# A change to a kernel

A Trainium2 kernel in Tile. Each change is traced through the code before it is run; then its result is given, and at the end why.

## The inputs

From the reference program:

~~~python
kernel_name = 'mk_adj_preln_d2_adj_512_cae5a0'
def setup_inputs(seed: int = 0):
    np.random.seed(seed)
    _w = jnp.asarray
    def _rec_inputs():
        import jax
        import jax.numpy as jnp
        _gk = jax.random.key(seed)
        x = -0.0002928 + 1 * jax.random.normal(jax.random.fold_in(_gk, 1), (4096, 512), jnp.float32)
        _w = (1.0 + jnp.arange(4096, dtype=jnp.float32)) ** -0.5
        _w = _w / _w.mean()
        _pij = jnp.clip(0.000976562 * _w[:, None] * _w[None, :], 0.0, 1.0)
        _a = jax.random.uniform(jax.random.fold_in(_gk, 2), (4096, 4096)) < _pij
        _af = _a.astype(jnp.float32)
        adj = _af
        return x, adj
    x, adj = _rec_inputs()
    def _L0_gnn_setup():
        import jax, jax.numpy as jnp
        import numpy as np
        N = 8192
        D_IN = 512
        D_OUT = 512
        NEG_BIG = -9000000000000000.0
        key = jax.random.key(seed)
        kx, ka, kw, kb, kn, ke = jax.random.split(key, 6)
        x = jax.random.normal(kx, (N, D_IN), dtype=jnp.float32)
        adj = (jax.random.uniform(ka, (N, N)) > 0.9).astype(jnp.float32)
        stdv = 1.0 / np.sqrt(D_OUT)
        weight = jax.random.uniform(kw, (D_IN, D_OUT), minval=-stdv, maxval=stdv, dtype=jnp.float32)
        bias = jax.random.uniform(kb, (D_OUT,), minval=-stdv, maxval=stdv, dtype=jnp.float32)
        node_w = jax.random.uniform(kn, (D_IN, 1), minval=-1.0, maxval=1.0, dtype=jnp.float32)
        stdv_e = 1.0 / np.sqrt(D_IN)
        edge_w = jax.random.uniform(ke, (D_IN, D_IN), minval=-stdv_e, maxval=stdv_e, dtype=jnp.float32)
        return {'x': x, 'adj': adj, 'weight': weight, 'bias': bias, 'node_w': node_w, 'edge_w': edge_w}
    _L0_gnn_all = _L0_gnn_setup()
    _L0_gnn_in = {k: v for k, v in _L0_gnn_all.items() if k in ('weight', 'bias', 'node_w', 'edge_w', )}
    del _L0_gnn_all
    def _L1_gnn_setup():
        import jax, jax.numpy as jnp
        import numpy as np
        N, IN_DIM, H, D = (4096, 512, 8, 64)
        NEG = -1000000000.0
        key = jax.random.key(seed)
        k1, k2, k3, k4, k5, k6 = jax.random.split(key, 6)
        data = jax.random.normal(k1, (N, IN_DIM), dtype=jnp.float32)
        r = jax.random.uniform(k2, (N, N), dtype=jnp.float32)
        connectivity = jnp.where(r < 0.05, 0.0, NEG).astype(jnp.float32)
        lim_w = float(np.sqrt(6.0 / (IN_DIM + H * D)))
        W = jax.random.uniform(k3, (H * D, IN_DIM), jnp.float32, -lim_w, lim_w)
        b = jnp.zeros((H * D,), jnp.float32)
        lim_p = float(np.sqrt(6.0 / (H * D + 1)))
        src_proj = jax.random.uniform(k4, (1, H, D), jnp.float32, -lim_p, lim_p)
        trg_proj = jax.random.uniform(k5, (1, H, D), jnp.float32, -lim_p, lim_p)
        return {'data': data, 'connectivity': connectivity, 'W': W, 'b': b, 'src_proj': src_proj, 'trg_proj': trg_proj}
    _L1_gnn_all = _L1_gnn_setup()
    _L1_gnn_in = {k: v for k, v in _L1_gnn_all.items() if k in ('W', 'b', 'src_proj', 'trg_proj', )}
    del _L1_gnn_all
    return {
        "x": x,
        "adj": adj,
        "L0_gnn_weight": _L0_gnn_in["weight"],
        "L0_gnn_bias": _L0_gnn_in["bias"],
        "L0_gnn_node_w": _L0_gnn_in["node_w"],
        "L0_gnn_edge_w": _L0_gnn_in["edge_w"],
        "L1_gnn_W": _L1_gnn_in["W"],
        "L1_gnn_b": _L1_gnn_in["b"],
        "L1_gnn_src_proj": _L1_gnn_in["src_proj"],
        "L1_gnn_trg_proj": _L1_gnn_in["trg_proj"],
    }
~~~

## The kernel

This version passes the check below.

~~~python
from contextlib import ExitStack
import concourse.bass as bass
import concourse.tile as tile
from concourse import bass_isa, mybir
from concourse._compat import with_exitstack
from concourse.masks import make_identity
FP = mybir.dt.float32
AF = mybir.ActivationFunctionType
ALU = mybir.AluOpType
AX = mybir.AxisListType
PSUM = bass.MemoryType.PSUM
DRAM = bass.MemoryType.DRAM
P = 128
NEG_BIG = -9000000000000000.0
EPS = 1e-5
SLOPE = 0.01
def row_bcast(ap, n, offset=0):
    return bass.AP(tensor=ap.tensor, offset=ap.offset + offset, ap=[[0, P], [1, n]])
@with_exitstack
def kernel_body(
    ctx: ExitStack,
    tc: tile.TileContext,
    x: bass.AP,
    adj: bass.AP,
    adj_t: bass.AP,
    weight: bass.AP,
    bias: bass.AP,
    node_w: bass.AP,
    edge_w: bass.AP,
    w1t: bass.AP,
    b1: bass.AP,
    src_proj: bass.AP,
    trg_proj: bass.AP,
    out: bass.AP,
):
    nc = tc.nc
    N, F = x.shape
    H, D = 8, 64
    HG = 4
    NT = N // P
    KC = F // P
    BL = 512
    NB = N // BL
    TB = BL // P
    const = ctx.enter_context(tc.tile_pool(name="const", bufs=1))
    dram = ctx.enter_context(tc.tile_pool(name="dram", bufs=1, space=DRAM))
    ident = const.tile([P, P], FP, name="ident")
    make_identity(nc, ident)
    eps = const.tile([P, 1], FP, name="eps")
    nc.vector.memset(eps, EPS)
    x1 = dram.tile([N, F], FP, name="x1")
    z_d = dram.tile([H * NT, P], FP, name="z_d")
    def relu_layernorm(h, xt, pool):
        st = pool.tile([P, 6], FP, name="st")
        nc.vector.bn_stats(st, xt)
        mv = pool.tile([P, 2], FP, name="mv")
        nc.vector.bn_aggr(mv, st)
        sd = pool.tile([P, 1], FP, name="sd")
        nc.scalar.activation(sd, mv[:, 1:2], AF.Sqrt, bias=eps)
        rs = pool.tile([P, 1], FP, name="rs")
        nc.vector.reciprocal(rs, sd)
        mr = pool.tile([P, 1], FP, name="mr")
        nc.vector.scalar_tensor_tensor(mr, mv[:, 0:1], -1.0, rs, op0=ALU.mult, op1=ALU.mult)
        nc.scalar.activation(h, xt, AF.Relu, bias=mr, scale=rs)
    e_d = dram.tile([N, N], FP, name="e_d")
    mx_d = dram.tile([NT, P], FP, name="mx_d")
    l0 = ExitStack()
    big = l0.enter_context(tc.tile_pool(name="l0", bufs=1))
    sup = big.tile([P, NT, F], FP, name="sup")
    na = big.tile([P, NT], FP, name="na")
    bias_b = big.tile([P, F], FP, name="bias_b")
    nc.scalar.dma_start(bias_b, row_bcast(bias, F))
    ones = big.tile([P, 1], FP, name="ones")
    nc.vector.memset(ones, 1.0)
    first = ExitStack()
    hep = first.enter_context(tc.tile_pool(name="het", bufs=1))
    he_t = hep.tile([P, KC, N], FP, name="he_t")
    with tc.tile_pool(name="w0", bufs=1) as wp, tc.tile_pool(name="a0", bufs=2) as ap_, tc.tile_pool(
        name="a0s", bufs=4
    ) as sp, tc.tile_pool(name="a0p", bufs=2, space=PSUM) as pp, tc.tile_pool(
        name="a0l", bufs=1, space=PSUM
    ) as lp:
        we = wp.tile([P, KC, F], FP, name="we")
        ws = wp.tile([P, KC, F], FP, name="ws")
        nw = wp.tile([P, KC], FP, name="nw")
        nc.scalar.dma_start(we, edge_w.rearrange("(k p) f -> p k f", p=P))
        nc.scalar.dma_start(ws, weight.rearrange("(k p) f -> p k f", p=P))
        nc.scalar.dma_start(nw, node_w)
        lg = lp.tile([P, NT], FP, name="lg")
        for b in range(NB):
            h_t = ap_.tile([P, KC, BL], FP, name="h_t")
            for j in range(TB):
                t = b * TB + j
                xt = sp.tile([P, F], FP, name="xt")
                nc.sync.dma_start(xt, x[t * P:(t + 1) * P, :])
                h = sp.tile([P, F], FP, name="h", bufs=2)
                relu_layernorm(h, xt, sp)
                pt = pp.tile([P, KC, P], FP, name="pt")
                for k in range(KC):
                    nc.tensor.transpose(pt[:, k, :], h[:, k * P:(k + 1) * P], ident)
                nc.vector.tensor_copy(h_t[:, :, j * P:(j + 1) * P], pt)
            for d in range(KC):
                pe = pp.tile([P, BL], FP, name="pe")
                for k in range(KC):
                    nc.tensor.matmul(pe, we[:, k, d * P:(d + 1) * P], h_t[:, k, :],
                                     start=(k == 0), stop=(k == KC - 1))
                nc.scalar.copy(he_t[:, d, b * BL:(b + 1) * BL], pe)
            for j in range(TB):
                t = b * TB + j
                ps = pp.tile([P, F], FP, name="ps")
                for k in range(KC):
                    nc.tensor.matmul(ps, h_t[:, k, j * P:(j + 1) * P], ws[:, k, :],
                                     start=(k == 0), stop=(k == KC - 1))
                for k in range(KC):
                    nc.tensor.matmul(lg[:, t:t + 1], h_t[:, k, j * P:(j + 1) * P], nw[:, k:k + 1],
                                     start=(k == 0), stop=(k == KC - 1))
                nc.vector.tensor_copy(sup[:, t, :], ps)
        m1 = sp.tile([P, 1], FP, name="m1")
        nc.vector.tensor_reduce(m1, lg, AX.X, ALU.max)
        m2 = sp.tile([P, 1], FP, name="m2")
        nc.gpsimd.partition_all_reduce(m2, m1, P, bass_isa.ReduceOp.max)
        m3 = sp.tile([P, 1], FP, name="m3")
        nc.vector.tensor_scalar(m3, m2, -1.0, None, ALU.mult)
        s1 = sp.tile([P, 1], FP, name="s1")
        nc.scalar.activation(na, lg, AF.Exp, bias=m3, accum_out=s1)
        s2 = sp.tile([P, 1], FP, name="s2")
        nc.gpsimd.partition_all_reduce(s2, s1, P, bass_isa.ReduceOp.add)
        s3 = sp.tile([P, 1], FP, name="s3")
        nc.vector.reciprocal(s3, s2)
        nc.vector.tensor_scalar(na, na, s3, None, ALU.mult)
    with tc.tile_pool(name="mx", bufs=1) as mxp, tc.tile_pool(name="b_a", bufs=6) as adjp, tc.tile_pool(
        name="b_e", bufs=4
    ) as esp, tc.tile_pool(name="b_m", bufs=2) as mkp, tc.tile_pool(name="b_s", bufs=2) as sp, tc.tile_pool(
        name="b_p", bufs=6, space=PSUM
    ) as p_e, tc.tile_pool(name="b_x", bufs=1, space=PSUM) as p_x:
        rm = mxp.tile([P, NT, NB], FP, name="rm")
        acc = mxp.tile([P, N], FP, name="acc")
        for i in range(NB):
            for j in range(i, NB):
                cols = slice(j * BL, (j + 1) * BL)
                for t in range(i * TB, (i + 1) * TB):
                    rows = slice(t * P, (t + 1) * P)
                    ar = adjp.tile([P, BL], FP, name="ar")
                    nc.sync.dma_start(ar, adj[rows, cols])
                    pe = p_e.tile([P, BL], FP, name="pe")
                    for k in range(KC):
                        nc.tensor.matmul(pe, he_t[:, k, rows], he_t[:, k, cols],
                                         start=(k == 0), stop=(k == KC - 1))
                    es = esp.tile([P, BL], FP, name="es")
                    nc.scalar.copy(es, pe)
                    nc.gpsimd.dma_start(e_d[rows, cols], es)
                    mk = mkp.tile([P, BL], FP, name="mk")
                    nc.vector.tensor_scalar(mk, ar, 0.0, NEG_BIG, ALU.is_le, ALU.mult)
                    nc.vector.tensor_tensor_reduce(mk, pe, mk, 1.0, NEG_BIG, ALU.add, ALU.max,
                                                   rm[:, t, j:j + 1])
                    if j > i:
                        ac = adjp.tile([P, BL], FP, name="ac")
                        nc.sync.dma_start(ac, adj_t[rows, cols])
                        mc = mkp.tile([P, BL], FP, name="mc")
                        nc.vector.tensor_scalar(mc, ac, 0.0, NEG_BIG, ALU.is_le, ALU.mult)
                        if t == 0:
                            nc.vector.tensor_tensor(acc[:, cols], pe, mc, ALU.add)
                        else:
                            nc.vector.tensor_tensor(mc, pe, mc, ALU.add)
                            nc.vector.tensor_tensor(acc[:, cols], acc[:, cols], mc, ALU.max)
            mx = sp.tile([P, TB], FP, name="mx")
            nc.vector.tensor_reduce(mx, rm[:, i * TB:(i + 1) * TB, i:NB], AX.X, ALU.max)
            if i > 0:
                pc = p_x.tile([P, TB, P], FP, name="pc")
                for j in range(TB):
                    t = i * TB + j
                    nc.tensor.transpose(pc[:, j, :], acc[:, t * P:(t + 1) * P], ident)
                cm = sp.tile([P, TB], FP, name="cm")
                nc.vector.tensor_reduce(cm, pc, AX.X, ALU.max)
                nc.vector.tensor_tensor(mx, mx, cm, ALU.max)
            pm = p_x.tile([TB, P], FP, name="pm")
            nc.tensor.transpose(pm, mx, ident)
            ms = sp.tile([TB, P], FP, name="ms")
            nc.vector.tensor_copy(ms, pm)
            nc.gpsimd.dma_start(mx_d[i * TB:(i + 1) * TB, :], ms)
    first.close()
    with tc.tile_pool(name="c_e", bufs=9) as etp, tc.tile_pool(name="c_b", bufs=4) as ebp, tc.tile_pool(
        name="c_a", bufs=12
    ) as adjp, tc.tile_pool(name="c_w", bufs=3) as wkp, tc.tile_pool(name="c_t", bufs=3) as atp, tc.tile_pool(
        name="c_m", bufs=2
    ) as mxp, tc.tile_pool(name="c_o", bufs=4) as iop, tc.tile_pool(name="c_s", bufs=2) as sp, tc.tile_pool(
        name="c_p", bufs=1, space=PSUM
    ) as p_o, tc.tile_pool(name="c_q", bufs=3, space=PSUM) as p_t, tc.tile_pool(
        name="c_r", bufs=1, space=PSUM
    ) as p_r, tc.manual_schedule():
        steps = [(b, m) for b in range(NB) for m in range(NT)]
        blk = {}
        src, aj, ex, at = {}, {}, {}, {}
        def rows_of(m):
            return slice(m * P, (m + 1) * P)
        def load(b, m):
            cols = slice(b * BL, (b + 1) * BL)
            if m == 0:
                mb = mxp.tile([P, BL], FP, name="mb")
                nc.gpsimd.dma_start(mb, row_bcast(mx_d, BL, b * BL))
                blk[b] = [mb, None, None, None]
            if m // TB <= b:
                et = etp.tile([P, BL], FP, name="et")
                nc.sync.dma_start(et, e_d[rows_of(m), cols])
                src[b, m] = et
            elif m % TB == 0:
                eb = ebp.tile([P, TB, BL], FP, name="eb")
                nc.sync.dma_start(eb, e_d[cols, m * P:m * P + BL].rearrange("(j p) f -> p j f", p=P))
                for i in range(TB):
                    src[b, m + i] = eb
            a = adjp.tile([P, BL], FP, name="a")
            nc.sync.dma_start(a, adj_t[rows_of(m), cols])
            aj[b, m] = a
        def turn(b, m):
            if m // TB > b:
                eb = src[b, m]
                pt = p_t.tile([P, BL], FP, name="pt")
                q = m % TB * P
                for j in range(TB):
                    nc.tensor.transpose(pt[:, j * P:(j + 1) * P], eb[:, j, q:q + P], ident)
                src[b, m] = pt
        def exps(b, m):
            mk = wkp.tile([P, BL], FP, name="mk")
            nc.vector.tensor_scalar(mk, aj[b, m], 0.0, NEG_BIG, ALU.is_le, ALU.mult)
            d = wkp.tile([P, BL], FP, name="d")
            nc.vector.tensor_tensor(d, src.pop((b, m)), blk[b][0], ALU.subtract)
            nc.vector.tensor_tensor(d, d, mk, ALU.add)
            e = wkp.tile([P, BL], FP, name="ex")
            nc.scalar.activation(e, d, AF.Exp)
            ex[b, m] = e
        def weigh(b, m):
            e = ex[b, m]
            w = atp.tile([P, BL], FP, name="at")
            nc.vector.tensor_tensor(w, e, aj.pop((b, m)), ALU.mult)
            at[b, m] = w
            if m == 0:
                return
            if m == 1:
                racc = mxp.tile([P, BL], FP, name="racc")
                blk[b][1] = racc
                nc.gpsimd.tensor_tensor(racc, ex.pop((b, 0)), e, ALU.add)
            else:
                racc = blk[b][1]
                nc.gpsimd.tensor_tensor(racc, racc, e, ALU.add)
            del ex[b, m]
        def gather(b, m):
            if m == 0:
                blk[b][2] = [p_o.tile([P, F], FP, name=f"po{j}") for j in range(TB)]
                blk[b][3] = []
                for j in range(TB):
                    xt = iop.tile([P, F], FP, name="xt")
                    nc.sync.dma_start(xt, x[rows_of(b * TB + j), :])
                    nc.gpsimd.tensor_tensor(xt, xt, bias_b, ALU.add)
                    blk[b][3].append(xt)
            mb, racc, po, xts = blk[b]
            last = m == NT - 1
            if last:
                rs = p_r.tile([P, TB], FP, name="rs")
                for j in range(TB):
                    nc.tensor.matmul(rs[:, j:j + 1], racc[:, j * P:(j + 1) * P], ones, start=True, stop=True)
                sc = sp.tile([P, TB], FP, name="sc")
                nc.vector.reciprocal(sc, rs)
                nc.vector.tensor_tensor(sc, sc, na[:, b * TB:(b + 1) * TB], ALU.mult)
            w = at.pop((b, m))
            for j in range(TB):
                nc.tensor.matmul(po[j], w[:, j * P:(j + 1) * P], sup[:, m, :], start=(m == 0), stop=last)
            if last:
                for j in range(TB):
                    ot = iop.tile([P, F], FP, name="ot")
                    nc.vector.scalar_tensor_tensor(ot, po[j], sc[:, j:j + 1], xts[j],
                                                   op0=ALU.mult, op1=ALU.add)
                    nc.gpsimd.dma_start(x1[rows_of(b * TB + j), :], ot)
        stages = ((load, 8), (turn, 3), (exps, 2), (weigh, 1), (gather, 0))
        for s in range(-8, len(steps)):
            for f, ahead in stages:
                if 0 <= s + ahead < len(steps):
                    f(*steps[s + ahead])
    l0.close()
    l1 = ctx.enter_context(tc.tile_pool(name="l1", bufs=1))
    va = l1.tile([P, NT, H, D], FP, name="va")
    g_m = l1.tile([P, H, NT], FP, name="g_m")
    d_m = l1.tile([P, H, NT], FP, name="d_m")
    gd_m = l1.tile([P, H, NT], FP, name="gd_m")
    ngd_m = l1.tile([P, H, NT], FP, name="ngd_m")
    ones = l1.tile([P, 1], FP, name="ones")
    nc.vector.memset(ones, 1.0)
    with tc.tile_pool(name="w1", bufs=1) as wp, tc.tile_pool(name="a1", bufs=3) as sp, tc.tile_pool(
        name="a1p", bufs=3, space=PSUM
    ) as pp:
        w1 = wp.tile([P, KC, F], FP, name="w1")
        nc.scalar.dma_start(w1, w1t.rearrange("(k p) f -> p k f", p=P))
        b1_b = wp.tile([P, F], FP, name="b1_b")
        nc.scalar.dma_start(b1_b, row_bcast(b1, F))
        sp_b = wp.tile([P, F], FP, name="sp_b")
        nc.scalar.dma_start(sp_b, row_bcast(src_proj, F))
        tp_b = wp.tile([P, F], FP, name="tp_b")
        nc.scalar.dma_start(tp_b, row_bcast(trg_proj, F))
        s_n = wp.tile([P, H, NT], FP, name="s_n")
        t_m = wp.tile([P, H, NT], FP, name="t_m")
        def heads(ap):
            return ap.rearrange("p (h d) -> p h d", h=H)
        for t in range(NT):
            xt = sp.tile([P, F], FP, name="xt", bufs=4)
            nc.sync.dma_start(xt, x1[t * P:(t + 1) * P, :])
            h = sp.tile([P, F], FP, name="h")
            relu_layernorm(h, xt, sp)
            pt = pp.tile([P, KC, P], FP, name="pt")
            for k in range(KC):
                nc.tensor.transpose(pt[:, k, :], h[:, k * P:(k + 1) * P], ident)
            h_t = sp.tile([P, KC, P], FP, name="h_t")
            nc.scalar.copy(h_t, pt)
            pd = pp.tile([P, F], FP, name="pd")
            for k in range(KC):
                nc.tensor.matmul(pd, h_t[:, k, :], w1[:, k, :], start=(k == 0), stop=(k == KC - 1))
            v = va[:, t, :, :]
            nc.vector.tensor_tensor(v, heads(pd), heads(b1_b), ALU.add)
            for prj, dst in ((sp_b, s_n), (tp_b, t_m)):
                pr = sp.tile([P, H, D], FP, name="pr")
                nc.gpsimd.tensor_tensor(pr, v, heads(prj), ALU.mult)
                nc.vector.tensor_reduce(dst[:, :, t], pr, AX.X, ALU.add)
        tm1 = wp.tile([P, H], FP, name="tm1")
        nc.vector.tensor_reduce(tm1, t_m, AX.X, ALU.max)
        tmx = wp.tile([P, H], FP, name="tmx")
        nc.gpsimd.partition_all_reduce(tmx, tm1, P, bass_isa.ReduceOp.max)
        tmx_b = tmx.unsqueeze(2).to_broadcast([P, H, NT])
        nc.vector.tensor_tensor(s_n, s_n, tmx_b, ALU.add)
        nc.vector.tensor_scalar(s_n, s_n, 0.0, None, ALU.max)
        nc.scalar.activation(s_n, s_n, AF.Exp, scale=-(1.0 - SLOPE))
        nc.vector.tensor_tensor(t_m, t_m, tmx_b, ALU.subtract)
        nc.scalar.activation(g_m, t_m, AF.Exp, scale=1.0 - SLOPE)
        nc.scalar.activation(d_m, t_m, AF.Exp, scale=SLOPE)
        nc.vector.tensor_tensor(gd_m, g_m, d_m, ALU.mult)
        nc.vector.tensor_scalar(ngd_m, gd_m, -1.0, None, ALU.mult)
        s_f = s_n.rearrange("p h t -> p (h t)")
        for c in range(H * NT // P):
            pz = pp.tile([P, KC, P], FP, name="pt")
            nc.tensor.transpose(pz[:, 0, :], s_f[:, c * P:(c + 1) * P], ident)
            zs = sp.tile([P, P], FP, name="zs")
            nc.vector.tensor_copy(zs, pz[:, 0, :])
            nc.sync.dma_start(z_d[c * P:(c + 1) * P, :], zs)
        for t in range(NT):
            for g in range(0, H, HG):
                v = va[:, t, g + 2:g + HG, :]
                dt_ = d_m[:, g + 2:g + HG, t:t + 1]
                nc.vector.tensor_tensor(v, v, dt_.to_broadcast([P, 2, D]), ALU.mult)
    WL = 1024
    HV = WL // BL
    WT = WL // P
    with tc.tile_pool(name="e", bufs=4) as ep, tc.tile_pool(name="z", bufs=2) as zp, tc.tile_pool(
        name="rl", bufs=2
    ) as rlp, tc.tile_pool(name="p", bufs=8) as prp, tc.tile_pool(name="ac", bufs=3) as acp, tc.tile_pool(
        name="io1", bufs=1
    ) as iop, tc.tile_pool(name="os", bufs=1) as osp, tc.tile_pool(name="s1", bufs=2) as sp, tc.tile_pool(
        name="p_v", bufs=1, space=PSUM
    ) as p_v, tc.tile_pool(name="p_t1", bufs=1, space=PSUM) as p_t, tc.manual_schedule():
        groups = [(b, g) for b in range(N // WL) for g in range(H // HG)]
        steps = [(i, m) for i in range(len(groups)) for m in range(NT)]
        zs_, ex, rl, pr, acc, pv, late = {}, {}, {}, {}, {}, {}, {}
        def load(i, m):
            b, g = groups[i]
            e = ep.tile([P, WL], FP, name="e")
            nc.sync.dma_start(e, adj_t[m * P:(m + 1) * P, b * WL:(b + 1) * WL])
            ex[i, m] = e
            if m == 0:
                z = zp.tile([P, HG, WL], FP, name="z")
                nc.gpsimd.dma_start(z, bass.AP(
                    tensor=z_d.tensor, offset=z_d.offset + g * HG * N + b * WL,
                    ap=[[0, P], [N, HG], [1, WL]]))
                zs_[i] = z
        def exps(i, m):
            g = groups[i][1]
            e = ex[i, m]
            nc.scalar.activation(e, e, AF.Exp)
            for k in range(2):
                h = g * HG + k
                r = rlp.tile([P, WL], FP, name="rl")
                nc.scalar.activation(r, zs_[i][:, k, :], AF.Relu,
                                     bias=ngd_m[:, h, m:m + 1], scale=d_m[:, h, m:m + 1])
                rl[i, m, k] = r
        def weigh(i, m):
            g = groups[i][1]
            e = ex.pop((i, m))
            for k in range(HG):
                h = g * HG + k
                w = prp.tile([P, WL], FP, name="pr")
                if k < 2:
                    nc.vector.scalar_tensor_tensor(w, rl.pop((i, m, k)), gd_m[:, h, m:m + 1], e,
                                                   op0=ALU.add, op1=ALU.mult)
                    if m < 2:
                        acc[i, k, m] = acp.tile([P, WL], FP, name=f"acc{k}")
                        nc.gpsimd.dma_start(acc[i, k, m], w)
                    else:
                        nc.gpsimd.dma_start(acc[i, k, m % 2], w, accum_op=ALU.add)
                else:
                    nc.vector.scalar_tensor_tensor(w, zs_[i][:, k, :], g_m[:, h, m:m + 1], e,
                                                   op0=ALU.max, op1=ALU.mult)
                pr[i, m, k] = w
        def gather(i, m):
            b, g = groups[i]
            if m == 0:
                pv[i] = ([[p_v.tile([P, BL], FP, name=f"pv{c}{q}") for q in range(HV)] for c in range(2)],
                         [p_v.tile([P, BL], FP, name=f"dn{q}") for q in range(HV)])
            v, dn = pv[i]
            flags = dict(start=(m == 0), stop=(m == NT - 1))
            for c in range(2):
                for q in range(HV):
                    for k in (2 * c, 2 * c + 1):
                        r = slice(k % 2 * D, k % 2 * D + D)
                        nc.tensor.matmul(v[c][q][r, :], va[:, m, g * HG + k, :],
                                         pr[i, m, k][:, q * BL:(q + 1) * BL], **flags)
            for q in range(HV):
                for k in (2, 3):
                    r = slice(k % 2 * D, k % 2 * D + D)
                    d = d_m[:, g * HG + k, m:m + 1]
                    nc.tensor.matmul(dn[q][r, :], d.to_broadcast([P, D]),
                                     pr[i, m, k][:, q * BL:(q + 1) * BL], **flags)
            for k in range(HG):
                pr.pop((i, m - 1, k), None)
            if m == NT - 1:
                os_ = [osp.tile([P, WL], FP, name=f"os{c}") for c in range(3)]
                for c in range(3):
                    for q in range(HV):
                        nc.scalar.copy(os_[c][:, q * BL:(q + 1) * BL], (v[c] if c < 2 else dn)[q])
                late[i] = os_
        def finish(i):
            b, g = groups[i]
            os_ = late.pop(i)
            rows = slice(b * WL, (b + 1) * WL)
            cols = slice(g * HG * D, (g + 1) * HG * D)
            y = iop.tile([P, WT, HG, D], FP, name="y")
            nc.gpsimd.dma_start(y, x1[rows, cols].rearrange("(j p) (h d) -> p j h d", p=P, h=HG))
            rd = sp.tile([P, WT, HG], FP, name="rd")
            ps = p_t.tile([P, WT, 2], FP, name="ps")
            for j in range(WT):
                for k in range(2):
                    for r in range(2):
                        nc.tensor.matmul(ps[:, j, k:k + 1], acc[i, k, r][:, j * P:(j + 1) * P], ones,
                                         start=(r == 0), stop=(r == 1))
            nc.vector.reciprocal(rd[:, :, 0:2], ps)
            yield
            for j in range(0, WT, 4):
                pt = p_t.tile([P, 4, P], FP, name="pt")
                for q in range(4):
                    nc.tensor.transpose(pt[:, q, :], os_[2][:, (j + q) * P:(j + q + 1) * P], ident)
                nc.vector.reciprocal(rd[:, j:j + 4, 2:4],
                                     pt.rearrange("p q (k d) -> p q k d", k=2)[:, :, :, 0])
                yield
            for j in range(0, WT, 2):
                pt = p_t.tile([P, 2, HG, D], FP, name="pt")
                for q in range(2):
                    for c in range(2):
                        nc.tensor.transpose(pt[:, q, 2 * c:2 * c + 2, :].rearrange("p k d -> p (k d)"),
                                            os_[c][:, (j + q) * P:(j + q + 1) * P], ident)
                o = sp.tile([P, 2, HG, D], FP, name="o")
                nc.vector.tensor_tensor(o, pt, rd[:, j:j + 2, :].unsqueeze(3).to_broadcast([P, 2, HG, D]),
                                        ALU.mult)
                nc.vector.tensor_tensor(y[:, j:j + 2], y[:, j:j + 2], o, ALU.add)
                if j + 2 < WT:
                    yield
            nc.gpsimd.dma_start(out[rows, cols].rearrange("(j p) (h d) -> p j h d", p=P, h=HG), y)
        stages = ((load, 3), (exps, 2), (weigh, 1), (gather, 0))
        for s in range(-3, len(steps)):
            for f, ahead in stages:
                if 0 <= s + ahead < len(steps):
                    f(*steps[s + ahead])
            if s >= NT:
                if s % NT == 0:
                    ending = finish(s // NT - 1)
                next(ending, None)
        for _ in finish(len(groups) - 1):
            pass
def kernel(**inputs):
    import numpy as np
    import concourse.bacc as bacc
    from concourse.bass_utils import run_bass_kernel_spmd
    def c(a):
        return np.ascontiguousarray(a)
    g = {k: np.asarray(v) for k, v in inputs.items()}
    arrays = {
        "x": c(g["x"]),
        "adj": c(g["adj"]),
        "adj_t": c(g["adj"].T),
        "weight": c(g["L0_gnn_weight"]),
        "bias": c(g["L0_gnn_bias"]),
        "node_w": c(g["L0_gnn_node_w"].reshape(-1, P).T),
        "edge_w": c(g["L0_gnn_edge_w"]),
        "w1t": c(g["L1_gnn_W"].T),
        "b1": c(g["L1_gnn_b"]),
        "src_proj": c(g["L1_gnn_src_proj"].reshape(-1)),
        "trg_proj": c(g["L1_gnn_trg_proj"].reshape(-1)),
    }
    arrays = {f"in_{k}_dram": v for k, v in arrays.items()}
    nc = bacc.Bacc("TRN2", target_bir_lowering=False, num_devices=1)
    args = [nc.dram_tensor(k, v.shape, mybir.dt.from_np(v.dtype), kind="ExternalInput").ap()
            for k, v in arrays.items()]
    args.append(nc.dram_tensor("out_0_dram", g["x"].shape, FP, kind="ExternalOutput").ap())
    with tile.TileContext(nc) as tc:
        kernel_body(tc, *args)
    r = run_bass_kernel_spmd(nc, [arrays], core_ids=[0])
    return r.results[0]["out_0_dram"]
~~~

## The check

Each version is built for the chip and then run in the instruction-level simulator with its race detector on. The run must end, and the outputs must be finite and agree with the reference within bounds. A version can fail by a data race, a semaphore race, a deadlock, NaN or inf, wrong values, a read of memory that it has not written, or a refusal by the build. The simulator fills memory that was never written with NaN and refuses most reads of bytes that still belong to an earlier tile. Tile gives a tile its slot at its first write; tiles of one tag take their slots in the order in which the code first writes them, while other ready work may be reordered; a deadlock over slots is found when the kernel is built. The race detector takes semaphore waits and drains, with what follows from them, as order. Queue order serves between TensorE's matmuls and transposes, except in the row-tile case below; on another engine it does not order a compute instruction's write after an earlier compute instruction's read, whatever the distance. It also counts as data races, when nothing orders them, two engines on one PSUM bank and 32-partition quadrant, reads included; two matmuls from different row tiles of one tiling mode into one bank and quadrant; and two Pool instructions in which different Q7 cores both read or both write the same 16 partitions, the cores being counted from each operand's start partition. A wait on an engine's compute instruction covers its earlier compute instructions. Most reads of SBUF or PSUM bytes last written under another tensor's name are refused, padding included.

## Change 1, to the kernel above

~~~diff
--- before.py
+++ after.py
@@ -282,7 +282,8 @@
     d_m = l1.tile([P, H, NT], FP, name="d_m")
     gd_m = l1.tile([P, H, NT], FP, name="gd_m")
     ngd_m = l1.tile([P, H, NT], FP, name="ngd_m")
-    ones = l1.tile([P, 1], FP, name="ones")
+    ld_m = l1.tile([P, H, NT], FP, name="ld_m")
+    ones = l1.tile([P, P // 4], FP, name="ones")
     nc.vector.memset(ones, 1.0)
     with tc.tile_pool(name="w1", bufs=1) as wp, tc.tile_pool(name="a1", bufs=3) as sp, tc.tile_pool(
         name="a1p", bufs=3, space=PSUM
@@ -329,6 +330,7 @@
         nc.vector.tensor_tensor(t_m, t_m, tmx_b, ALU.subtract)
         nc.scalar.activation(g_m, t_m, AF.Exp, scale=1.0 - SLOPE)
         nc.scalar.activation(d_m, t_m, AF.Exp, scale=SLOPE)
+        nc.vector.tensor_scalar(ld_m, t_m, SLOPE, None, ALU.mult)
         nc.vector.tensor_tensor(gd_m, g_m, d_m, ALU.mult)
         nc.vector.tensor_scalar(ngd_m, gd_m, -1.0, None, ALU.mult)
         s_f = s_n.rearrange("p h t -> p (h t)")
@@ -340,132 +342,151 @@
             nc.sync.dma_start(z_d[c * P:(c + 1) * P, :], zs)
         for t in range(NT):
             for g in range(0, H, HG):
-                v = va[:, t, g + 2:g + HG, :]
-                dt_ = d_m[:, g + 2:g + HG, t:t + 1]
+                v = va[:, t, g + 1:g + 3, :]
+                dt_ = d_m[:, g + 1:g + 3, t:t + 1]
                 nc.vector.tensor_tensor(v, v, dt_.to_broadcast([P, 2, D]), ALU.mult)
     WL = 1024
     HV = WL // BL
     WT = WL // P
-    with tc.tile_pool(name="e", bufs=4) as ep, tc.tile_pool(name="z", bufs=2) as zp, tc.tile_pool(
-        name="rl", bufs=2
-    ) as rlp, tc.tile_pool(name="p", bufs=8) as prp, tc.tile_pool(name="ac", bufs=3) as acp, tc.tile_pool(
-        name="io1", bufs=1
-    ) as iop, tc.tile_pool(name="os", bufs=1) as osp, tc.tile_pool(name="s1", bufs=2) as sp, tc.tile_pool(
-        name="p_v", bufs=1, space=PSUM
-    ) as p_v, tc.tile_pool(name="p_t1", bufs=1, space=PSUM) as p_t, tc.manual_schedule():
+    Q = P // 4
+    with tc.tile_pool(name="e", bufs=3) as ep, tc.tile_pool(name="e3", bufs=2) as e3p, tc.tile_pool(
+        name="z", bufs=6
+    ) as zp, tc.tile_pool(name="rl", bufs=2) as rlp, tc.tile_pool(name="p", bufs=2) as prp, tc.tile_pool(
+        name="ac", bufs=2
+    ) as acp, tc.tile_pool(name="io1", bufs=2) as iop, tc.tile_pool(name="os", bufs=1) as osp, tc.tile_pool(
+        name="s1", bufs=1
+    ) as sp, tc.tile_pool(name="p_v", bufs=1, space=PSUM) as p_v, tc.tile_pool(
+        name="p_x", bufs=1, space=PSUM
+    ) as p_x, tc.tile_pool(name="p_t1", bufs=1, space=PSUM) as p_t, tc.manual_schedule():
         groups = [(b, g) for b in range(N // WL) for g in range(H // HG)]
         steps = [(i, m) for i in range(len(groups)) for m in range(NT)]
-        zs_, ex, rl, pr, acc, pv, late = {}, {}, {}, {}, {}, {}, {}
+        zs_, ra, ex, e3, rl, pr, acc, pv, late = {}, {}, {}, {}, {}, {}, {}, {}, {}
+        ORDER = (3, 0, 1, 2)
         def load(i, m):
             b, g = groups[i]
             e = ep.tile([P, WL], FP, name="e")
             nc.sync.dma_start(e, adj_t[m * P:(m + 1) * P, b * WL:(b + 1) * WL])
-            ex[i, m] = e
+            ra[i, m] = e
             if m == 0:
-                z = zp.tile([P, HG, WL], FP, name="z")
-                nc.gpsimd.dma_start(z, bass.AP(
-                    tensor=z_d.tensor, offset=z_d.offset + g * HG * N + b * WL,
-                    ap=[[0, P], [N, HG], [1, WL]]))
-                zs_[i] = z
+                for k in ORDER:
+                    z = zp.tile([P, WL], FP, name="z")
+                    nc.scalar.dma_start(z, row_bcast(z_d, WL, (g * HG + k) * N + b * WL))
+                    zs_[i, k] = z
         def exps(i, m):
-            g = groups[i][1]
-            e = ex[i, m]
-            nc.scalar.activation(e, e, AF.Exp)
-            for k in range(2):
-                h = g * HG + k
-                r = rlp.tile([P, WL], FP, name="rl")
-                nc.scalar.activation(r, zs_[i][:, k, :], AF.Relu,
-                                     bias=ngd_m[:, h, m:m + 1], scale=d_m[:, h, m:m + 1])
-                rl[i, m, k] = r
+            x_ = p_x.tile([P, WL], FP, name="ex")
+            nc.scalar.activation(x_, ra.pop((i, m)), AF.Exp)
+            ex[i, m] = x_
+        def factors(i, m):
+            h = groups[i][1] * HG
+            x_ = e3p.tile([P, WL], FP, name="e3")
+            nc.scalar.activation(x_, ra[i, m], AF.Exp, bias=ld_m[:, h + 3, m:m + 1])
+            e3[i, m] = x_
+            r = rlp.tile([P, WL], FP, name="rl")
+            nc.scalar.activation(r, zs_[i, 0], AF.Relu, bias=ngd_m[:, h, m:m + 1], scale=d_m[:, h, m:m + 1])
+            rl[i, m] = r
         def weigh(i, m):
-            g = groups[i][1]
-            e = ex.pop((i, m))
-            for k in range(HG):
-                h = g * HG + k
-                w = prp.tile([P, WL], FP, name="pr")
-                if k < 2:
-                    nc.vector.scalar_tensor_tensor(w, rl.pop((i, m, k)), gd_m[:, h, m:m + 1], e,
+            h = groups[i][1] * HG
+            x_ = ex.pop((i, m))
+            for k in ORDER:
+                w = prp.tile([P, WL], FP, name=f"pr{k}", bufs=4 if k == 0 else 3 if k == 3 else 2)
+                if k == 0:
+                    nc.vector.scalar_tensor_tensor(w, rl.pop((i, m)), gd_m[:, h, m:m + 1], x_,
                                                    op0=ALU.add, op1=ALU.mult)
-                    if m < 2:
-                        acc[i, k, m] = acp.tile([P, WL], FP, name=f"acc{k}")
-                        nc.gpsimd.dma_start(acc[i, k, m], w)
-                    else:
-                        nc.gpsimd.dma_start(acc[i, k, m % 2], w, accum_op=ALU.add)
                 else:
-                    nc.vector.scalar_tensor_tensor(w, zs_[i][:, k, :], g_m[:, h, m:m + 1], e,
+                    nc.vector.scalar_tensor_tensor(w, zs_[i, k], g_m[:, h + k, m:m + 1],
+                                                   e3.pop((i, m)) if k == 3 else x_,
                                                    op0=ALU.max, op1=ALU.mult)
                 pr[i, m, k] = w
+            w = pr[i, m, 3]
+            if m == 1:
+                acc[i, 3] = acp.tile([P, WL], FP, name="acc3")
+                nc.gpsimd.tensor_tensor(acc[i, 3], pr[i, 0, 3], w, ALU.add)
+            elif m > 1:
+                nc.gpsimd.tensor_tensor(acc[i, 3], acc[i, 3], w, ALU.add)
+            w = pr[i, m, 0]
+            if m < 2:
+                acc[i, m] = acp.tile([P, WL], FP, name=f"acc{m}")
+                nc.gpsimd.dma_start(acc[i, m], w)
+            else:
+                nc.gpsimd.dma_start(acc[i, m % 2], w, accum_op=ALU.add)
         def gather(i, m):
             b, g = groups[i]
             if m == 0:
                 pv[i] = ([[p_v.tile([P, BL], FP, name=f"pv{c}{q}") for q in range(HV)] for c in range(2)],
-                         [p_v.tile([P, BL], FP, name=f"dn{q}") for q in range(HV)])
+                         p_v.tile([P, BL], FP, name="dn"))
             v, dn = pv[i]
             flags = dict(start=(m == 0), stop=(m == NT - 1))
-            for c in range(2):
+            for c, pair in enumerate(((3, 0), (1, 2))):
                 for q in range(HV):
-                    for k in (2 * c, 2 * c + 1):
-                        r = slice(k % 2 * D, k % 2 * D + D)
-                        nc.tensor.matmul(v[c][q][r, :], va[:, m, g * HG + k, :],
+                    for r, k in enumerate(pair):
+                        nc.tensor.matmul(v[c][q][r * D:(r + 1) * D, :], va[:, m, g * HG + k, :],
                                          pr[i, m, k][:, q * BL:(q + 1) * BL], **flags)
-            for q in range(HV):
-                for k in (2, 3):
-                    r = slice(k % 2 * D, k % 2 * D + D)
-                    d = d_m[:, g * HG + k, m:m + 1]
-                    nc.tensor.matmul(dn[q][r, :], d.to_broadcast([P, D]),
+            for k in (1, 2):
+                d = d_m[:, g * HG + k, m:m + 1]
+                for q in range(HV):
+                    r = (k - 1) * 2 + q
+                    nc.tensor.matmul(dn[r * Q:(r + 1) * Q, :], d.to_broadcast([P, Q]),
                                      pr[i, m, k][:, q * BL:(q + 1) * BL], **flags)
             for k in range(HG):
                 pr.pop((i, m - 1, k), None)
             if m == NT - 1:
-                os_ = [osp.tile([P, WL], FP, name=f"os{c}") for c in range(3)]
-                for c in range(3):
+                os_ = [[osp.tile([P, BL], FP, name=f"os{c}{q}") for q in range(HV)] for c in range(2)]
+                od = osp.tile([P, BL], FP, name="od")
+                for c in range(2):
                     for q in range(HV):
-                        nc.scalar.copy(os_[c][:, q * BL:(q + 1) * BL], (v[c] if c < 2 else dn)[q])
-                late[i] = os_
+                        nc.scalar.copy(os_[c][q], v[c][q])
+                nc.scalar.copy(od, dn)
+                late[i] = os_, od
         def finish(i):
             b, g = groups[i]
-            os_ = late.pop(i)
-            rows = slice(b * WL, (b + 1) * WL)
-            cols = slice(g * HG * D, (g + 1) * HG * D)
-            y = iop.tile([P, WT, HG, D], FP, name="y")
-            nc.gpsimd.dma_start(y, x1[rows, cols].rearrange("(j p) (h d) -> p j h d", p=P, h=HG))
+            os_, od = late.pop(i)
             rd = sp.tile([P, WT, HG], FP, name="rd")
-            ps = p_t.tile([P, WT, 2], FP, name="ps")
-            for j in range(WT):
-                for k in range(2):
-                    for r in range(2):
-                        nc.tensor.matmul(ps[:, j, k:k + 1], acc[i, k, r][:, j * P:(j + 1) * P], ones,
-                                         start=(r == 0), stop=(r == 1))
-            nc.vector.reciprocal(rd[:, :, 0:2], ps)
+            def dens(src, two):
+                pt = p_t.tile([P, WT // HV, P], FP, name="pt")
+                for j in range(WT // HV):
+                    nc.tensor.transpose(pt[:, j, :], src[:, j * P:(j + 1) * P], ident)
+                nc.vector.reciprocal(rd[:, :, two].rearrange("p (q j) k -> p j k q", q=HV),
+                                     pt.rearrange("p j (k q d) -> p j k q d", k=2, q=HV)[:, :, :, :, 0])
+            dens(od, slice(2, 4))
             yield
-            for j in range(0, WT, 4):
-                pt = p_t.tile([P, 4, P], FP, name="pt")
-                for q in range(4):
-                    nc.tensor.transpose(pt[:, q, :], os_[2][:, (j + q) * P:(j + q + 1) * P], ident)
-                nc.vector.reciprocal(rd[:, j:j + 4, 2:4],
-                                     pt.rearrange("p q (k d) -> p q k d", k=2)[:, :, :, 0])
-                yield
+            ps = p_t.tile([P, BL], FP, name="pt")
+            for q in range(HV):
+                s = slice(q * BL, (q + 1) * BL)
+                nc.tensor.matmul(ps[q * Q:(q + 1) * Q, :], ones, acc[i, 3][:, s], start=True, stop=True)
+                r = HV + q
+                nc.tensor.matmul(ps[r * Q:(r + 1) * Q, :], ones, acc[i, 0][:, s], start=True, stop=False)
+                nc.tensor.matmul(ps[r * Q:(r + 1) * Q, :], ones, acc[i, 1][:, s], start=False, stop=True)
+            oa = osp.tile([P, BL], FP, name="oa")
+            nc.scalar.copy(oa, ps)
+            yield
+            dens(oa, slice(0, 2))
+            yield
             for j in range(0, WT, 2):
+                rows = slice(b * WL + j * P, b * WL + (j + 2) * P)
+                y = iop.tile([P, 2, HG, D], FP, name="y")
+                cols = slice(g * HG * D, (g + 1) * HG * D)
+                nc.scalar.dma_start(y, x1[rows, cols].rearrange("(j p) (h d) -> p j h d", p=P, h=HG))
                 pt = p_t.tile([P, 2, HG, D], FP, name="pt")
                 for q in range(2):
                     for c in range(2):
+                        s = (j + q) * P % BL
                         nc.tensor.transpose(pt[:, q, 2 * c:2 * c + 2, :].rearrange("p k d -> p (k d)"),
-                                            os_[c][:, (j + q) * P:(j + q + 1) * P], ident)
+                                            os_[c][(j + q) * P // BL][:, s:s + P], ident)
                 o = sp.tile([P, 2, HG, D], FP, name="o")
                 nc.vector.tensor_tensor(o, pt, rd[:, j:j + 2, :].unsqueeze(3).to_broadcast([P, 2, HG, D]),
                                         ALU.mult)
-                nc.vector.tensor_tensor(y[:, j:j + 2], y[:, j:j + 2], o, ALU.add)
-                if j + 2 < WT:
-                    yield
-            nc.gpsimd.dma_start(out[rows, cols].rearrange("(j p) (h d) -> p j h d", p=P, h=HG), y)
-        stages = ((load, 3), (exps, 2), (weigh, 1), (gather, 0))
+                nc.vector.tensor_tensor(y[:, :, 0:3, :], y[:, :, 0:3, :], o[:, :, 1:4, :], ALU.add)
+                nc.vector.tensor_tensor(y[:, :, 3, :], y[:, :, 3, :], o[:, :, 0, :], ALU.add)
+                nc.scalar.dma_start(out[rows, cols].rearrange("(j p) (h d) -> p j h d", p=P, h=HG), y)
+                yield
+        stages = ((load, 3), (exps, 1), (weigh, 1), (factors, 2), (gather, 0))
         for s in range(-3, len(steps)):
             for f, ahead in stages:
                 if 0 <= s + ahead < len(steps):
                     f(*steps[s + ahead])
-            if s >= NT:
-                if s % NT == 0:
-                    ending = finish(s // NT - 1)
+            if s > NT and s % NT == 3:
+                ending = finish(s // NT - 1)
+            if s > NT and s % NT >= 3:
                 next(ending, None)
         for _ in finish(len(groups) - 1):
             pass
~~~

### Trace

1. Hunks in order.
   - `ones` grows to [P, 32] and `ld_m` [P, H, NT] is added.
   - `ld_m` is written from `t_m`.
   - The `d_m` scaling of `va` moves to heads g+1 and g+2.
   - The last phase gets new pools. `e` has 3 slots, `e3` 2, `z` 6 one-row tiles, `rl` 2, `pr0..pr3` 4/2/2/3, `acc3/acc0/acc1` 2 each, and `ex` moves to PSUM. `dn` becomes one bank.
   - `load` issues four `z` DMAs from `nc.scalar`; `factors` is new; `exps` moves to one step ahead.
   - `finish` is rewritten and starts at `s % NT == 3`.

2. `ld_m`: `nc.vector.tensor_scalar(ld_m, t_m, SLOPE, None, ALU.mult)` follows the subtraction of `tmx_b`, so exp(adj + ld_m) equals e·d_m. Head 3's weight is max(z, g)·e·d with `va` unscaled. Head 0 is (relu(d·z − gd) + gd)·e = max(d·z, gd)·e, also unscaled. Heads 1 and 2 use scaled `va` and take `d_m` in the denominator. The algebra holds for all four.

3. PSUM banks: `pv00, pv01, pv10, pv11, dn` are five, `ex` at 1024 fp32 is two, and `pt` is one. The total is eight. In `weigh` only `x_` lies in PSUM; the other tensor input, `rl` or `z`, is in SBUF. That respects the one-PSUM-tensor-input rule that the Trainium skill states under PSUM.

4. SBUF, in bytes: va 65536, five maps 5120, ones 128, ident 512, eps 32 if padded; subtotal 71328. Then e 12288, e3 8192, z 24576, rl 8192, pr 11 × 4096 = 45056, acc 24576, y 4096, os/od/oa 6 × 2048 = 12288, rd 128, o 2048. The total is 212768 against about 212992 (208 KiB). It fits by about 224 bytes if nothing else is reserved.

5. Does `start` on one part of `dn` or `ps` spoil another? The parts are 32-partition slices at 0, 32, 64 and 96. The Trainium skill's PSUM page has `first_mm` clear a bank only in the quadrants written. Each quadrant holds one group, so the groups are independent. All contractions use 128 rows, so no second row tile appears.

6. Head order in `finish`: `os_[0]` holds heads 3, 0 and `os_[1]` holds 1, 2. `dens(od, slice(2, 4))` reads rows (k, q, 32), giving rd columns 2, 3 for heads 1, 2. `oa` gives column 0 from `acc3` and column 1 from acc0 + acc1. The additions put `o[:, :, 1:4]` into heads 0..2 and `o[:, :, 0]` into head 3. This matches. `"p (q j) k -> p j k q"` restores block q·4 + j, also right.

7. Rotation of the per-step tiles:
   - `e`: at step s, `load(s+3)` needs the slot of s, last read by `exps(s)` at step s−1. Three slots suffice.
   - `e3`, `rl`: `factors(s+2)` follows `weigh(s+1)`.
   - `pr1`: `weigh(s+1)` needs `gather(s-1)`, already issued.
   - `ex`: one slot; `exps(s+1)` follows `weigh(s)`.
   - At s = −2 `factors(0,0)` runs, and at s = −1 `exps` and `weigh` of (0,0), so `ra` and `e3` exist when popped.

8. `finish(0)` begins at s = 35, after `gather(0,31)` at s = 31, and has seven yields, ending well before s = 63, when the `os` tiles are rewritten. `acc3` of group 1 is first written at s = 32 in its second slot. `finish(7)` runs after the loop. These close.

9. Rotation of `z`. Group 0 writes `for k in ORDER` = 3, 0, 1, 2 into slots 0, 1, 2, 3. Group 1's `load(1,0)` falls at s = 32 − 3 = 29. Its z3 takes slot 4 and its z0 slot 5. Its z1 finds no free slot: the other four are held by group 0's z3, z0, z1 and z2.

10. When is one of them free? The last reader of group 0's z0 is the Relu of `factors(0,31)`, issued at s = 29 after the DMAs, and that of its z3, z1 and z2 is `weigh(0,31)`, `scalar_tensor_tensor(w, zs_[i, k], ...)`, issued at s = 30. So the third DMA at s = 29 waits for an instruction that comes later in the code. Can that instruction run while the DMA waits?

11. The DMA is `nc.scalar.dma_start(z, row_bcast(...))`, so its wait sits on the ScalarE sequencer. The Trainium skill's DMA page states that DMA engines do not wait on semaphores: the issuing sequencer does so before dispatch. Behind that DMA in the code, on the same engine, stand `exps(0,30)` and `factors(0,31)` of step 29 and `exps(0,31)` of step 30. `weigh(0,31)` at k = 3 reads `e3` from `factors(0,31)`, and VectorE reaches it after `weigh(0,30)`, which needs `ex` from `exps(0,30)`. Both producers are behind the waiting DMA.

12. In written order this is closed for each slot: z1's DMA → release of one of group 0's rows → `factors(0,31)`, directly for z0, or for the others through `weigh(0,31)`, which also needs `exps(0,30)` → ScalarE behind z1's DMA. The old code had no such wait. Its `z` was one tile per group in two slots, and its DMA was on `nc.gpsimd`.

13. Could reordering open it? Ordinary Tile scheduling may let other ready work pass a write that has no slot, and the ACTIVATEs would then go first. This block, however, stands under `tc.manual_schedule()`, and the printed lines give nothing that moves `exps(0,30)` ahead. What that context does with a write lacking a slot is not shown. If it keeps each engine's code order, the cycle is certain at the first group change.

14. Remaining: the `y` loads and `out` stores on ScalarE wait only for work issued earlier, since a slot two trips back was stored before. The stores wait for VectorE additions whose inputs were issued before them. The Pool additions to `acc3` use full 128-partition operands, so each core stays on its own partitions. Nothing further.

15. Weighing: values, banks and space come out right, the last narrowly. The one serious fault is the `z` rotation, six slots against eight wanted at s = 29, with the wait on the queue that must feed the releasing reader. The deliberate `ORDER` hints that a late slot was foreseen, and a scheduler free to defer the DMA would make it pass. With manual order the forecast is a deadlock over slots found at build.

Verdict before the run: it deadlocks (chance of passing: 42 in 100).

### Result

The version deadlocked.

~~~text
DeadlockException: Deadlock detected!
Tile e_11479 (needed by I-11480, InstDMACopy from kernel.py::368) is waiting for a slot of tag 'e' (without tag= or offset=, a tile's tag is its name) of pool 'e' (bufs=3); all of that tag's slots are held by e_11381, e_11411, e_11441.
Tile z_11447 (needed by I-11448, InstDMACopy from kernel.py::373) is waiting for a slot of tag 'z' (without tag= or offset=, a tile's tag is its name) of pool 'z' (bufs=6); all of that tag's slots are held by z_10532, z_10534, z_10536, z_10538, z_11443, z_11445.
If the tiles on a line above must be live at the same time, raise bufs= for their tag or give some of them another tag.
  line 518, in kernel: with tile.TileContext(nc) as tc:
~~~

## Trying a fix

Steps 9 to 12 found it: z_11447 is group 1's third row, heads 1's `z`, and all six slots are held, z_11443 and z_11445 being its own. Tile e_11479 queues behind. The last two rows must be requested after `weigh(0,31)`.

~~~diff
--- before.py
+++ after.py
@@ -368,6 +368,6 @@
             nc.sync.dma_start(e, adj_t[m * P:(m + 1) * P, b * WL:(b + 1) * WL])
             ra[i, m] = e
-            if m == 0:
-                for k in ORDER:
+            if m in (0, 2):
+                for k in ORDER[m:m + 2]:
                     z = zp.tile([P, WL], FP, name="z")
                     nc.scalar.dma_start(z, row_bcast(z_d, WL, (g * HG + k) * N + b * WL))
~~~

Rows 3 and 0 load at s = 29 into free slots; rows 1 and 2 at s = 31, after `factors(0,31)` and `weigh(0,31)` released two slots, and before `weigh(1,0)` reads them. In group 0 they load at s = -1, also ahead of `weigh(0,0)`. Later groups repeat this with two slots free each time. Space stays at 212768 bytes. The remaining risk is the narrow space margin or a fault in `finish` that the deadlock hid. Chance of passing: 83 in 100.

The patched version passed the check.

The run confirms that deferring two of four rows breaks the cycle. It cures the fault: at s = 31 the readers that release both slots come earlier in the code. It was not run on a chip. Rows 1 and 2 lose two steps of prefetch. Tile e_11479 is held by the same cycle, though its DMA is on `nc.sync`: it needs the slot of the tile from `load(0, 30)`, whose last reader, `exps(0, 30)`, stands behind the waiting z DMA. "must be requested after `weigh(0,31)`" overstates.

## Why change 1 failed

Under `tc.manual_schedule()`, a write with no slot is a deadlock when the release of every held slot of its tag depends on work behind the write on its own engine's queue. The message names the waiting tiles and the held slots; that the release stands behind the write on ScalarE's queue follows from the printed code. Before the change a group's `z` was one tile in a pool of two, so the next group's write took the slot of the group before last, long read out, and its DMA stood on `nc.gpsimd`.

On a chip. The build stops while the instructions are being ordered, so no program exists and nothing reaches a chip.

The trace in hindsight. The forecast of a deadlock was right, and steps 9 to 12 decided it. Step 13 rested on how `tc.manual_schedule()` treats a write without a slot, which no printed line showed; the message settles that nothing carried `exps(0, 30)` past the waiting DMA. Step 15's remark on `ORDER` was a guess. The tight space of step 4 (212768 bytes against about 208 KiB) and the eight PSUM banks of step 3 stand unchanged in the patched version, which passed, so for the check those doubts close.

To carry over. When a prefetch under `tc.manual_schedule()` is split into several tiles of one tag, count the slots live at the group change and find, for each write lacking one, whether the last reader of each held slot is issued later. If for every held slot that reader, or any work it depends on, stands behind the write on the write's own engine queue, the order is a cycle; a producer ahead of the write on that queue does no harm.
